# A change to a kernel

A Trainium2 kernel in Tile. Each change is traced through the code before it is run; then its result is given, and at the end why.

## The inputs

From the reference program:

~~~python
kernel_name = 'mk_recurrent_d1_jaxref_r4_6749d9'
~~~

The reference program's inputs, by name, type and shape:

~~~text
L0_attn_x: float32 [8, 512, 512]
L0_attn_Wq: float32 [512, 512]
L0_attn_bq: float32 [512]
L0_attn_Wk: float32 [512, 512]
L0_attn_bk: float32 [512]
L0_attn_Wv: float32 [512, 512]
L0_attn_bv: float32 [512]
L0_attn_Wo: float32 [512, 512]
L0_attn_bo: float32 [512]
L0_ffn_SU_ug: float32 [512]
L0_ffn_SU_dp: float32 [2048]
L0_ffn_Wscale_ug: float32 [4096]
L0_ffn_Wscale_dp: float32 [512]
L0_ffn_W_up: float32 [2048, 512]
L0_ffn_W_gate: float32 [2048, 512]
L0_ffn_W_down: float32 [512, 2048]
~~~

## The kernel

This version passes the check below.

~~~python
from contextlib import ExitStack, contextmanager
import concourse.bass as bass
import concourse.tile as tile
from concourse import mybir
from concourse.masks import make_identity
from concourse._compat import with_exitstack
F32 = mybir.dt.float32
AF = mybir.ActivationFunctionType
ALU = mybir.AluOpType
PSUM = bass.MemoryType.PSUM
DRAM = bass.MemoryType.DRAM
P1, P2, P7, P3, P4, P5, P6 = range(7)
@with_exitstack
def kernel_body(
    ctx: ExitStack,
    tc: tile.TileContext,
    x: bass.AP,
    wq_t: bass.AP,
    wk_t: bass.AP,
    wv_t: bass.AP,
    wo_t: bass.AP,
    wup_t: bass.AP,
    wgate_t: bass.AP,
    wdown_t: bass.AP,
    cols: bass.AP,
    bo: bass.AP,
    wscale_dp: bass.AP,
    out: bass.AP,
):
    nc = tc.nc
    P = 128
    B, L, D = x.shape
    FF = wup_t.shape[1]
    KD = D // P
    NT = L // P
    NF = FF // P
    NG = NF // 2
    NU = NG // 2
    H = L // 2
    EPS = 1e-5
    QSCALE = 32 ** -0.5
    const = ctx.enter_context(tc.tile_pool(name="const", bufs=1))
    xop = ctx.enter_context(tc.tile_pool(name="xop", bufs=1))
    xip = ctx.enter_context(tc.tile_pool(name="xip", bufs=1))
    hop = ctx.enter_context(tc.tile_pool(name="hop", bufs=2))
    wpool = ctx.enter_context(tc.tile_pool(name="wpool", bufs=4))
    xin = ctx.enter_context(tc.tile_pool(name="xin", bufs=1))
    t8 = ctx.enter_context(tc.tile_pool(name="t8", bufs=6))
    snap = ctx.enter_context(tc.tile_pool(name="snap", bufs=6))
    small = ctx.enter_context(tc.tile_pool(name="small", bufs=2))
    ps = ctx.enter_context(tc.tile_pool(name="ps", bufs=2, space=PSUM))
    dram = ctx.enter_context(tc.tile_pool(name="dram", bufs=1, space=DRAM))
    @contextmanager
    def background(behind=150):
        at = tc.cur_priority
        tc.cur_priority = at + behind
        yield
        tc.cur_priority = at
    cols_sb = const.tile([P, cols.shape[1]], F32, tag="cols", name="cols_sb")
    offs = {}
    at = 0
    for name, n in (
        ("bq", KD), ("bk", KD), ("bv", KD), ("su_ug", KD),
        ("su_dp", NF), ("w_up", NF), ("w_gate", NF),
    ):
        offs[name] = at
        at += n
    def col(name, i, n=1):
        return cols_sb[:, offs[name] + i : offs[name] + i + n]
    bo_r = const.tile([P, D], F32, tag="bo_r", name="bo_r")
    wsc_r = const.tile([P, P], F32, tag="wsc_r", name="wsc_r")
    ident = const.tile([P, P], F32, tag="ident", name="ident")
    had = const.tile([P, P], F32, tag="had", name="had")
    ones = const.tile([P, 1], F32, tag="ones", name="ones")
    su_ug = const.tile([P, KD], F32, tag="su_ug", name="su_ug")
    su_dp = const.tile([P, NF], F32, tag="su_dp", name="su_dp")
    def load_x(b, t=None, parts=1):
        if t is None:
            t = xin.tile([P, 3, 7, P], F32, tag="x", name=f"x_{b}")
            t = t.rearrange("p c s e -> p (c s e)")[:, : NT * D].rearrange("p (n d) -> p n d", n=NT)
        n = NT // parts
        for i in range(0, NT, n):
            nc.sync.dma_start(
                t[:, i : i + n], x[b, i * P : (i + n) * P, :].rearrange("(n p) d -> p n d", p=P)
            )
        return t
    def layernorm(b, xt, parts=1):
        n = NT // parts
        for i in range(0, NT, n):
            mv = small.tile([P, n, 2], F32, tag="mv", name=f"mv_{b}_{i}")
            for t in range(n):
                st = small.tile([P, 6], F32, tag="st", name=f"st_{b}_{i}_{t}")
                nc.vector.bn_stats(st, xt[:, i + t, :])
                nc.vector.bn_aggr(mv[:, t, :], st)
            rstd = small.tile([P, n], F32, tag="rstd", name=f"rstd_{b}_{i}")
            nc.vector.tensor_scalar(rstd, mv[:, :, 1], EPS, None, ALU.add)
            nc.scalar.activation(rstd, rstd, AF.Sqrt)
            nc.vector.reciprocal(rstd, rstd)
            for t in range(n):
                nc.vector.tensor_scalar(
                    xt[:, i + t, :], xt[:, i + t, :], mv[:, t, 0:1], rstd[:, t : t + 1],
                    ALU.subtract, ALU.mult,
                )
    def new_x(p, pool):
        return pool.tile([P, 7, 4, H], F32, tag="h" if pool is hop else "xo", name=f"xo_{p}")
    def new_inner(p):
        return xip.tile([P, 7, 3, H], F32, tag="xi", name=f"xi_{p}")
    def transposed(b, xt, xo):
        s = b % 2
        for t in range(NT):
            pt = ps.tile([P, KD, P], F32, tag="t", name=f"pt_{b}_{t}")
            for c in range(KD):
                nc.tensor.transpose(pt[:, c, :], xt[:, t, c * P : (c + 1) * P], ident)
            q = 2 * (t // 2)
            o = xo[:, :, q : q + 2, t % 2 * P : t % 2 * P + P]
            if s == 0:
                nc.scalar.copy(o[:, P1 : P2 + 1], pt.rearrange("p (h j) t -> p h j t", h=2))
            else:
                b12, b22 = pt[:, 0:2], pt[:, 2:4]
                nc.scalar.copy(o[:, P3], b22)
                nc.vector.tensor_tensor(o[:, P5], b12, o[:, P1], ALU.subtract)
                nc.vector.tensor_tensor(o[:, P6], b22, o[:, P5], ALU.subtract)
                nc.vector.tensor_tensor(o[:, P7], o[:, P3], b12, ALU.subtract)
        if s == 1:
            o = xo
            nc.vector.tensor_tensor(o[:, P4], o[:, P2], o[:, P6], ALU.subtract)
    def inner_tokens(xo, xi):
        nc.vector.tensor_tensor(xi[:, :, P5 - P4], xo[:, :, P7], xo[:, :, P1], ALU.subtract)
        nc.vector.tensor_tensor(xi[:, :, P6 - P4], xo[:, :, P3], xi[:, :, P5 - P4], ALU.subtract)
        nc.vector.tensor_tensor(xi[:, :, 0], xo[:, :, P2], xi[:, :, P6 - P4], ALU.subtract)
    def inner_t3(xo, factors):
        for i in factors:
            nc.vector.tensor_tensor(xo[:, i, P7], xo[:, i, P3], xo[:, i, P7], ALU.subtract)
    def inner_factor(xo, xi, i):
        return lambda k: xo[:, i, k] if k < P4 else xi[:, i, k - P4]
    def encode_tokens(eng, o):
        eng.tensor_tensor(o[..., P5, :], o[..., P7, :], o[..., P1, :], ALU.subtract)
        eng.tensor_tensor(o[..., P6, :], o[..., P3, :], o[..., P5, :], ALU.subtract)
        eng.tensor_tensor(o[..., P4, :], o[..., P2, :], o[..., P6, :], ALU.subtract)
        eng.tensor_tensor(o[..., P7, :], o[..., P3, :], o[..., P7, :], ALU.subtract)
    def encode_weights(eng, w):
        w = w.rearrange("p j s e -> p s j e") if len(w.shape) == 4 else w
        eng.tensor_tensor(w[:, P5], w[:, P7], w[:, P4], ALU.add)
        eng.tensor_tensor(w[:, P6], w[:, P5], w[:, P1], ALU.subtract)
        eng.tensor_tensor(w[:, P3], w[:, P2], w[:, P6], ALU.subtract)
        eng.tensor_tensor(w[:, P7], w[:, P1], w[:, P7], ALU.subtract)
    kept = {}
    inner = {}
    def new_w(name):
        return wpool.tile([P, 2, 7, P], F32, tag="w", name=f"w_{name}")
    def keep_w(name, w):
        d = dram.tile([P, 2 * 7 * P], F32, tag=f"d_{name}", name=f"d_{name}")
        nc.sync.dma_start(d, w.rearrange("p j s e -> p (j s e)"))
        kept[name] = d
        return w
    def stream_w(name):
        w = new_w("%s_%s" % (name[0], name[1] if type(name[1]) is int else "%d_%d" % name[1]))
        if name[0] == "gu":
            u, i = name[1]
            nc.sync.dma_start(w, inner[u][:, i])
        elif name[0] == "down":
            h, i = name[1]
            w = by_factor(w, 4)
            nc.sync.dma_start(w, wd[h][:, i])
        else:
            nc.sync.dma_start(flat(w), kept["%s_%d" % name])
            if name[0] == "o":
                w = by_factor(w)
        return w
    def raw_w(name, src, n0, dn, step, c0, dc):
        w = new_w(name)
        for a in range(2):
            tiles = src[:, c0 + a * dc : c0 + a * dc + P].rearrange("(n p) e -> p n e", p=P)
            for b in range(2):
                n = n0 + b * dn
                place = (P1, P2, P7, P4)[2 * a + b]
                nc.sync.dma_start(w[:, :, place, :], tiles[:, n : n + step + 1 : step])
        return w
    def flat(w):
        return w.rearrange("p j s e -> p (j s e)")
    def by_factor(w, n=1):
        w = flat(w) if len(w.shape) == 4 else w
        w = w[:, : 7 * n * 2 * P] if n == 1 else w[:, : n * 2 * P]
        return w.rearrange("p (s e) -> p s e", e=2 * P)
    def rows_w(w, src, n0, dn):
        for a in range(2):
            for b in range(2):
                n = n0 + b * dn
                nc.sync.dma_start(
                    w[:, (P1, P2, P7, P4)[2 * a + b]], src[n * P : (n + 1) * P, a * 2 * P : (a + 1) * 2 * P]
                )
    wd = [dram.tile([P, 7, 4, 2 * P], F32, tag=f"d_down_{h}", name=f"d_down_{h}") for h in range(2)]
    def down_w(u, j):
        t = t8.tile([P, 2, 7, P], F32, tag="t", name=f"wd_{u}_{j}")
        w = by_factor(t)
        rows_w(w, wd_f, u + NU * j, NG)
        def encode():
            encode_weights(nc.vector, w)
            nc.sync.dma_start(wd[u // 2][:, :, 2 * (u % 2) + j], w)
        at(8, encode)
    def inner_w(m, u, w0, w1):
        if u not in inner:
            inner[u] = dram.tile([P, 7, 2, 7, P], F32, tag=f"d_gu_{u}", name=f"d_gu_{u}")
        d = inner[u][:, :, ("gate", "up").index(m)]
        def store(c, t):
            nc.sync.dma_start(d[:, :, c, :], t)
        store(P1, w0[:, 0])
        store(P2, w0[:, 1])
        store(P4, w1[:, 1])
        t = xin.tile([P, 3, 7, P], F32, tag="x", name=f"s_{m}_{u}")
        nc.vector.tensor_tensor(t[:, 0], w1[:, 0], w1[:, 1], ALU.add)
        store(P5, t[:, 0])
        nc.vector.tensor_tensor(t[:, 1], t[:, 0], w0[:, 0], ALU.subtract)
        store(P6, t[:, 1])
        nc.vector.tensor_tensor(t[:, 2], w0[:, 1], t[:, 1], ALU.subtract)
        store(P3, t[:, 2])
        def s3():
            with background():
                nc.vector.tensor_tensor(t[:, 0], w0[:, 0], w1[:, 0], ALU.subtract)
                store(P7, t[:, 0])
        at(7, s3)
    agenda = []
    now = [0, 0]
    def at(place, fn):
        agenda.append((now[0] + place, now[1], fn))
        now[1] += 1
    def advance(n):
        end = now[0] + n
        while agenda and min(agenda)[0] < end:
            step = min(agenda, key=lambda e: e[:2])
            agenda.remove(step)
            now[0] = max(now[0], step[0])
            step[2]()
        now[0] = end
    def drain():
        advance(max([0] + [e[0] + 1 - now[0] for e in agenda]))
    def bank(tag, name, n):
        return ps.tile([P, n, L // n], F32, tag=tag, bufs={"px": 3, "py": 1, "pz": 2}[tag], name=f"{tag}_{name}")
    def group(name, ws, rhs, dst, then, bias=(None, None)):
        n = len(ws)
        u = n
        def product(p, i, first):
            for k in range(n):
                r = rhs(k, i)
                nc.tensor.matmul(
                    p.rearrange("p a t -> p (a t)") if len(r.shape) == 2 else p, ws[k][:, i, :], r,
                    start=(first and k == 0), stop=(k == n - 1), skip_group_check=True,
                )
        def snapshot(what, i):
            s = snap.tile([P, L], F32, tag="s", name=f"{what}_{name}")
            b = bias[min(i, 1)]
            p = px.rearrange("p a t -> p (a t)")
            if b is None:
                nc.scalar.copy(s, p)
            else:
                nc.scalar.activation(s, p, AF.Identity, bias=b)
            return s
        def output(i, s, p):
            nc.vector.tensor_tensor(dst[i], s, p.rearrange("p a t -> p (a t)"), ALU.add)
        px, py, pz = (bank(t, name, 2) for t in ("px", "py", "pz"))
        sums = {}
        def p1():
            product(px, P1, True)
            sums["a"] = snapshot("sa", 0)
        def p2():
            product(py, P2, True)
            output(0, sums["a"], py)
        def p6():
            product(px, P6, False)
            sums["b"] = snapshot("sb", 1)
        def p7():
            product(pz, P7, True)
        def p5():
            product(px, P5, False)
            sums["c"] = snapshot("sc", 2)
            output(2, sums["c"], pz)
        def p3():
            product(px, P3, False)
        def p4():
            product(pz, P4, False)
            output(1, sums["b"], pz)
            then(px.rearrange("p a t -> p (a t)"))
        at(0, p1)
        at(u, p2)
        at(3 * u, p6)
        at(5 * u, p7)
        at(6 * u, p5)
        at(9 * u, p3)
        at(11 * u, p4)
        advance(7 * u)
        between()
    def token_groups(name, n, tok, wts, dst, add=None, early=None, done=None):
        px, py, pz = {}, {}, {}
        sums, ws = {}, {}
        def product(p, i, g, first, ks=None):
            if i not in ws:
                ws[i] = wts(i)
            for k in ks or range(n):
                t = tok(k, i)
                for c in range(2):
                    nc.tensor.matmul(
                        p[:, c], t[:, (2 * g + c) * P : (2 * g + c + 1) * P], ws[i](k),
                        start=(first and k == 0 and c == 0), stop=(k == n - 1), skip_group_check=True,
                    )
        def read(what, o, a, s, g):
            if o is None:
                o = snap.tile([P, 2, 2 * P], F32, tag="s", name=f"{what}_{name}_{g}")
            if add is None:
                nc.scalar.copy(o, px[g])
            else:
                nc.vector.tensor_tensor(o, px[g], add(a, s, g), ALU.add)
            return o
        def output(o, p, a, s, g):
            nc.vector.tensor_tensor(dst(a, s, g), o, p, ALU.add)
            if done:
                done(a, s, g)
        def p1(g, ks=None):
            if g not in px:
                px[g] = bank("px", f"{name}_{g}", 2)
            product(px[g], P1, g, True, ks)
            if ks is None or n - 1 in ks:
                sums["a", g] = read("sa", None, 0, 0, g)
        def p7(g, ks=None):
            if g not in pz:
                pz[g] = bank("pz", f"{name}_{g}", 2)
            product(pz[g], P7, g, True, ks)
        def p2(g):
            py[g] = bank("py", f"{name}_{g}", 2)
            product(py[g], P2, g, True)
            output(sums["a", g], py[g], 0, 0, g)
        def p6(g):
            product(px[g], P6, g, False)
            sums["b", g] = read("sb", None, 1, 0, g)
        def p5(g):
            product(px[g], P5, g, False)
            s = read("sc", None, 1, 1, g)
            output(s, pz[g], 1, 1, g)
        def p3(g):
            product(px[g], P3, g, False)
            read("", dst(0, 1, g), 0, 1, g)
            if done:
                done(0, 1, g)
        def p4(g):
            product(pz[g], P4, g, False)
            output(sums["b", g], pz[g], 1, 0, g)
        steps = [(p, g) for p in (p1, p7) for g in range(2)]
        place = 0
        if early:
            a, b = range(early), range(early, n)
            for p, g in steps:
                at(place, lambda p=p, g=g: p(g, a))
                place += early
            place = max([place] + [e[0] - now[0] for e in agenda])
            for p, g in steps:
                at(place, lambda p=p, g=g: p(g, b))
                place += n - early
            steps = []
        steps += [(p2, 0), (p6, 0), (p2, 1), (p6, 1)]
        steps += [(p, g) for p in (p5, p3, p4) for g in range(2)]
        for p, g in steps:
            at(place, lambda p=p, g=g: p(g))
            place += n
        advance(place)
        between()
    def block_product(name, w, x, out, add, done):
        px, py, pz = (bank(t, name, 2) for t in ("px", "py", "pz"))
        sums = {}
        def product(p, i, first):
            for lane in range(2):
                nc.tensor.matmul(
                    p[:, lane], w[:, lane, i, :], x(i),
                    start=(first and lane == 0), stop=True, skip_group_check=True,
                )
        def read(what, m, q):
            s = snap.tile([P, 2, H], F32, tag="s", name=f"{what}_{name}")
            if add is None:
                nc.scalar.copy(s, px)
            else:
                nc.vector.tensor_tensor(s, px, add[:, m, :, q], ALU.add)
            return s
        def p1():
            product(px, P1, True)
            sums["a"] = read("sa", 0, 0)
        def p2():
            product(py, P2, True)
            nc.vector.tensor_tensor(out[:, 0, :, 0], sums["a"], py, ALU.add)
        def p7():
            product(pz, P7, True)
        def p6():
            product(px, P6, False)
            sums["b"] = read("sb", 1, 0)
        def p5():
            product(px, P5, False)
            sums["c"] = read("sc", 1, 1)
            nc.vector.tensor_tensor(out[:, 1, :, 1], sums["c"], pz, ALU.add)
        def p3():
            product(px, P3, False)
            if add is None:
                nc.scalar.copy(out[:, 0, :, 1], px)
            else:
                nc.vector.tensor_tensor(out[:, 0, :, 1], px, add[:, 0, :, 1], ALU.add)
        def p4():
            product(pz, P4, False)
            nc.vector.tensor_tensor(out[:, 1, :, 0], sums["b"], pz, ALU.add)
            if done:
                done()
        for place, fn in ((0, p1), (2, p2), (3, p7), (4, p6), (8, p5), (12, p3), (13, p4)):
            at(place, fn)
        advance(7)
    def x_rhs(xo):
        return lambda k, i: xo[:, i, k : k + 3 : 2, :]
    def attention(p, xo, get_w, behind):
        n = iter(range(6))
        co = hop.tile([P, 2, 7, L], F32, tag="h", name=f"co_{p}")
        def project(m, g, then):
            w = get_w(m, g)
            r = t8.tile([P, 2, 2, L], F32, tag="t", name=f"{m}_{p}_{g}")
            b = (col("b" + m, g), col("b" + m, g + 2))
            def whole(px):
                nc.scalar.activation(r[:, 0, 1], px, AF.Identity, bias=b[0])
                then(r)
            group(
                f"{m}_{p}_{g}", [w[:, 0], w[:, 1]], x_rhs(xo),
                (r[:, 0, 0], r[:, 1, 0], r[:, 1, 1]), whole, b,
            )
            behind.get(next(n), lambda: None)()
        def elu_plus_one(r, name):
            neg = t8.tile([P, 2, 2, L], F32, tag="t", name=f"neg_{name}")
            for h in range(2):
                nc.scalar.activation(neg[:, h], r[:, h], AF.Relu, scale=-1.0)
                nc.scalar.activation(neg[:, h], neg[:, h], AF.Exp, scale=-1.0)
                nc.vector.scalar_tensor_tensor(r[:, h], r[:, h], 1.0, neg[:, h], ALU.add, ALU.max)
        def heads(g):
            phi = {}
            def with_k(k):
                phi["k"] = k
                elu_plus_one(k, f"k_{p}_{g}")
            def with_v(v):
                k = phi["k"]
                for h in range(2):
                    nc.gpsimd.tensor_tensor(v[:, h], v[:, h], k[:, h], ALU.mult)
                    for s in range(2):
                        nc.vector.tensor_tensor_scan(
                            k[:, h, s], ones.to_broadcast([P, L]), v[:, h, s], 0.0, ALU.mult, ALU.add
                        )
            def with_q(q):
                k = phi["k"]
                elu_plus_one(q, f"q_{p}_{g}")
                for h in range(2):
                    nc.vector.scalar_tensor_tensor(
                        co[:, g, h : h + 3 : 2, :], k[:, h], QSCALE, q[:, h], ALU.mult, ALU.mult
                    )
                encode_tokens(nc.gpsimd, co[:, g])
            project("k", g, with_k)
            project("v", g, with_v)
            project("q", g, with_q)
        for g in range(2):
            heads(g)
        return co
    def put_by(name, t):
        d = dram.tile([P, NT * D], F32, tag=f"d_{name}", name=f"d_{name}")
        nc.sync.dma_start(d, t.rearrange("p n d -> p (n d)"))
        kept[name] = d
    def fetch(name):
        t = t8.tile([P, NT, D], F32, tag="t", name=name)
        nc.sync.dma_start(t.rearrange("p n d -> p (n d)"), kept[name])
        return t
    def block(t, a, g):
        return t[:, 2 * g : 2 * g + 2, a * 2 * P : (a + 1) * 2 * P]
    def project_out(p, co, get_w):
        ws = [get_w("o", k) for k in range(2)]
        r = [t8.tile([P, NT, D], F32, tag="t", name=f"o_{p}_{s}") for s in range(2)]
        def bias(a, s, g):
            return bo_r[:, a * 2 * P : (a + 1) * 2 * P].unsqueeze(1).to_broadcast([P, 2, 2 * P])
        token_groups(
            f"o_{p}", 2, lambda k, i: co[:, k, i, :], lambda i: lambda k: ws[k][:, i],
            lambda a, s, g: block(r[s], a, g), bias,
        )
        for s in range(2):
            put_by(f"s_{p}_{s}", r[s])
    def gate(p, f, xo, get_w):
        w = get_w("gate", f)
        g = t8.tile([P, 2, 2, L], F32, tag="t", name=f"g_{p}_{f}")
        def with_gate(px):
            nc.scalar.activation(g[:, 0, 0], g[:, 0, 0], AF.Silu, scale=col("w_gate", f))
            nc.scalar.activation(g[:, 0, 1], px, AF.Silu, scale=col("w_gate", f))
            nc.scalar.activation(g[:, 1], g[:, 1], AF.Silu, scale=col("w_gate", f + NG))
        group(
            f"gate_{p}_{f}", [w[:, 0], w[:, 1]], x_rhs(xo),
            (g[:, 0, 0], g[:, 1, 0], g[:, 1, 1]), with_gate,
        )
        return g
    def up(p, f, g, xo, ho, get_w):
        w = get_w("up", f)
        r = t8.tile([P, 2, 2, L], F32, tag="t", name=f"u_{p}_{f}")
        def with_up(px):
            nc.gpsimd.tensor_tensor(ho[:, P1], g[:, 0, 0], r[:, 0, 0], ALU.mult)
            nc.vector.tensor_tensor(ho[:, P7], g[:, 0, 1], px, ALU.mult)
            nc.gpsimd.tensor_tensor(ho[:, P2 : P3 + 1 : 2], g[:, 1], r[:, 1], ALU.mult)
            encode_tokens(nc.gpsimd, ho)
        group(
            f"up_{p}_{f}", [w[:, 0], w[:, 1]], x_rhs(xo),
            (r[:, 0, 0], r[:, 1, 0], r[:, 1, 1]), with_up,
        )
    def hidden_unit(p, u, x, ho, get_w, last):
        def new(name):
            return t8.tile([P, 2, 2, 2, H], F32, tag="t", name=f"{name}_{p}_{u}")
        def outer(i, out, add=None, done=None):
            w = get_w("gu", (u, i))
            block_product(f"gu_{p}_{u}_{i}", w, x(i), out, add, done)
        def whole(t, lane):
            return t[:, :, lane].rearrange("p m q t -> p m (q t)")
        def sub(eng, c, a, b):
            eng.tensor_tensor(ho[:, :, c], ho[:, :, a], ho[:, :, b], ALU.subtract)
        def gated(t, a, s, eng):
            g = whole(t, 0)
            for m in range(2):
                nc.scalar.activation(g[:, m], g[:, m], AF.Silu, scale=col("w_gate", u + m * NU + a * NG))
            eng.tensor_tensor(ho[:, :, (P1, P7, P2, P3)[2 * a + s]], g, whole(t, 1), ALU.mult)
        eng = nc.vector if last else nc.gpsimd
        ra, rv, ru1 = new("a"), new("v"), new("u1")
        rest = {}
        def with_u1():
            rest["u3"] = r = new("u3")
            for m in range(2):
                nc.gpsimd.tensor_tensor(r[:, m], ru1[:, m], rv[:, m], ALU.add)
        def with_r():
            for m in range(2):
                nc.gpsimd.tensor_tensor(rv[:, m], rv[:, m], rr[:, m], ALU.add)
            gated(rv, 1, 1, nc.gpsimd)
        def with_c12():
            gated(rest["u3"], 0, 1, eng)
            sub(eng, P5, P7, P1)
            sub(eng, P6, P3, P5)
            sub(eng, P7, P3, P7)
        def with_c21():
            gated(ru1, 1, 0, eng)
            sub(eng, P4, P2, P6)
        outer(P1, ra)
        outer(P5, rv)
        outer(P6, ru1, ra, with_u1)
        outer(P2, ra, ra, lambda: gated(ra, 0, 0, nc.gpsimd))
        rr = new("r")
        outer(P7, rr, ru1, with_r)
        while "u3" not in rest:
            advance(1)
        outer(P3, rest["u3"], rest["u3"], with_c12)
        outer(P4, ru1, rr, with_c21)
    def down(p, half, hos, get_w, ds=None, ss=None, ys=None):
        if half == 0:
            ds = [t8.tile([P, NT, D], F32, tag="t", name=f"dn_{p}_{s}") for s in range(2)]
        parts = {}
        def gated(a, s, g):
            d, r, y = (block(t[s], a, g) for t in (ds, ss, ys))
            nc.scalar.activation(d, d, AF.Silu)
            last = p == B // 2 - 1 and (a, s) == (1, 0)
            (nc.vector if last else nc.gpsimd).tensor_tensor(r, r, d, ALU.mult)
            nc.vector.tensor_tensor(y, y, r, ALU.add)
            parts[s, g] = parts.get((s, g), 0) + 1
            if parts[s, g] == 2:
                nc.sync.dma_start(
                    out[2 * p + s, 2 * g * P : (2 * g + 2) * P].rearrange("(n p) d -> p n d", p=P),
                    ys[s][:, 2 * g : 2 * g + 2],
                )
        def wts(i):
            w = get_w("down", (half, i))
            return lambda k: w[:, k]
        def at_ds(a, s, g):
            return block(ds[s], a, g)
        token_groups(
            f"dn_{p}_{half}", 4, lambda k, i: hos[k // 2][:, k % 2, i, :], wts, at_ds,
            at_ds if half else None, 3 if p == 0 else 2, gated if half else None,
        )
        if half == 0:
            for s in range(2):
                put_by(f"d_{p}_{s}", ds[s])
    def load_y(p, s):
        y = t8.tile([P, NT, D], F32, tag="t", name=f"y_{p}_{s}")
        nc.sync.dma_start(y, x[2 * p + s].rearrange("(n p) d -> p n d", p=P))
        return y
    def butterfly(eng, dst, src, h):
        s = src.rearrange("p (a t h) e -> p a t h e", t=2, h=h)
        d = dst.rearrange("p (a t h) e -> p a t h e", t=2, h=h)
        eng.tensor_tensor(d[:, :, 0], s[:, :, 0], s[:, :, 1], ALU.add)
        eng.tensor_tensor(d[:, :, 1], s[:, :, 0], s[:, :, 1], ALU.subtract)
    def folded_w(name, src, f):
        w = raw_w(f"{name}_{f}", src, 0, 2, 1, f * P, NG * P)
        places = (slice(P1, P7 + 1, 2), slice(P2, P4 + 1, 3))
        rs = []
        def butterflies():
            t = t8.tile([P, 2, 2, 2, 2, P], F32, tag="t", name=f"r_{name}_{f}")
            r2, r = t[:, 0], t[:, 1]
            rs.append(r)
            a, b = (w[:, :, place, :] for place in places)
            nc.vector.tensor_tensor(r2[:, 0], a, b, ALU.add)
            nc.vector.tensor_tensor(r2[:, 1], a, b, ALU.subtract)
            nc.vector.tensor_tensor(r[:, :, 0], r2[:, :, 0], r2[:, :, 1], ALU.add)
            nc.vector.tensor_tensor(r[:, :, 1], r2[:, :, 0], r2[:, :, 1], ALU.subtract)
        def fold():
            for b in range(2):
                p = ps.tile([P, 2, 2, P], F32, tag="t", name=f"pw_{name}_{f}_{b}")
                tc.keep_in_program_order(
                    nc.tensor.matmul(
                        p.rearrange("p j a e -> p (j a e)"), had,
                        rs[0][:, b].rearrange("p j a e -> p (j a e)"), start=True, stop=True,
                    )
                )
                for j in range(2):
                    nc.scalar.activation(
                        w[:, j, places[b], :], p[:, j], AF.Copy, scale=su_ug[:, 2 * b + j : 2 * b + j + 1]
                    )
            encode_weights(nc.vector, w)
            folded[name, f] = w
            if f >= NU:
                with background():
                    inner_w(name, f - NU, folded[name, f - NU], w)
        return w, [(10, butterflies), (5, fold)]
    folded = {}
    wd_f = dram.tile([FF, D], F32, tag="wd_f", name="wd_f")
    def down_tiles(rs):
        n = NF * P
        r = [rs[:, i * n : (i + 1) * n].rearrange("p (c e) -> p c e", c=NF) for i in range(2)]
        return r + [rs[:, 2 * n : 2 * n + n // 2].rearrange("p (c e) -> p c e", c=NF)]
    def load_down(o, rs):
        r = rs[o % 2]
        nc.sync.dma_start(r, wdown_t[:, o * P : (o + 1) * P].rearrange("(c p) e -> p c e", p=P))
        nc.sync.dma_start(wsc_r, wscale_dp[o * P : (o + 1) * P].partition_broadcast(P))
    def butterflies_down(o, rs):
        r, r2 = rs[o % 2], rs[2]
        nc.vector.tensor_tensor(r, r, wsc_r.unsqueeze(1).to_broadcast([P, NF, P]), ALU.mult)
        for e in range(2):
            half = r[:, :, e * P // 2 : (e + 1) * P // 2]
            butterfly(nc.vector, r2, half, 8)
            butterfly(nc.vector, half, r2, 4)
            butterfly(nc.vector, r2, half, 2)
            butterfly(nc.vector, half, r2, 1)
        return r
    def fold_down(o, r):
        for a in range(NF // 4):
            p = ps.tile([P, 4, P], F32, tag="t", name=f"pwd_{o}_{a}")
            tc.keep_in_program_order(
                nc.tensor.matmul(
                    p.rearrange("p c e -> p (c e)"), had,
                    r[:, 4 * a : 4 * a + 4].rearrange("p c e -> p (c e)"), start=True, stop=True,
                )
            )
            for c in range(4):
                nc.scalar.activation(
                    r[:, 4 * a + c], p[:, c], AF.Copy, scale=su_dp[:, 4 * a + c : 4 * a + c + 1]
                )
        nc.sync.dma_start(wd_f[:, o * P : (o + 1) * P].rearrange("(c p) e -> p c e", p=P), r)
    sources = {"q": wq_t, "k": wk_t, "v": wv_t}
    def first_w(m, g):
        if m == "gate":
            return folded_w(m, wgate_t, g)
        if m == "up":
            return folded_w(m, wup_t, g)
        name, eng = f"{m}_{g}", nc.gpsimd
        if m == "o":
            t = new_w(name)
            w = by_factor(t)
            rows_w(w, wo_t, g, 2)
        else:
            t = w = raw_w(name, sources[m], 0, 2, 1, g * P, 2 * P)
        def encode():
            encode_weights(eng, w)
            keep_w(name, t)
        return w, [(5, encode)]
    def later_w(m, g):
        return stream_w((m, g)), []
    queue = []
    def list_attention(first, p, between=()):
        keys = [(m, g) for g in range(2) for m in ("k", "v", "q")]
        queue.extend((first, *key) for key in keys[:1] + list(between) + keys[1:])
    def list_ffn(first, out_first, out):
        o = [(out_first, "o", g) for g in range(2)] if out else []
        for u in range(NU):
            if first:
                keys = [(True, m, f) for m in ("gate", "up") for f in (u, u + NU)]
                keys[2:2] = o
            else:
                keys = [(False, "gu", (u, i)) for i in (P1, P5, P6, P2, P7, P3, P4)] + o
            o = []
            queue.extend(keys)
            if u % 2:
                queue.extend((False, "down", (u // 2, i)) for i in (P1, P7, P2, P6, P5, P3, P4))
    list_attention(True, 0)
    list_attention(False, 1, [("o", 0), ("o", 1)])
    queue[7:9] = [(True, "o", 0), (True, "o", 1)]
    list_ffn(True, False, True)
    list_ffn(False, False, False)
    for p in range(2, B // 2):
        list_attention(False, p)
        list_ffn(False, False, True)
    ahead = []
    def ask(n):
        while queue and len(ahead) < n:
            first, m, g = queue.pop(0)
            w, steps = (first_w if first else later_w)(m, g)
            ahead.append({"key": (m, g), "w": w, "steps": steps, "traced": 0, "asked": 0, "place": 0})
    def step_of(e):
        def step():
            if e["traced"] < len(e["steps"]):
                e["traced"] += 1
                e["steps"][e["traced"] - 1][1]()
        return step
    def get_w(m, g):
        ask(3)
        e = ahead.pop(0)
        w = e["w"]
        assert e["key"] == (m, g), (e["key"], m, g)
        for _ in e["steps"]:
            step_of(e)()
        for i, e in enumerate(ahead):
            left = i > 0 and e["key"][0] != "o"
            while e["asked"] < len(e["steps"]) - left:
                e["place"] = max(now[0] + e["steps"][e["asked"]][0], e["place"] + 4)
                at(e["place"] - now[0], step_of(e))
                e["asked"] += 1
        return w
    xs = [load_x(b, t8.tile([P, NT, D], F32, tag="t", name=f"x_{b}"), parts=2) for b in range(2)]
    nc.scalar.dma_start(cols_sb, cols)
    nc.scalar.dma_start(bo_r, bo.partition_broadcast(P))
    make_identity(nc, ident)
    had2 = t8.tile([P, P], F32, tag="t", name="had2")
    src = ident
    for i in range(7):
        dst = had if i % 2 == 0 else had2
        s = src.rearrange("p (a t h) -> p a t h", t=2, h=1 << i)
        d = dst.rearrange("p (a t h) -> p a t h", t=2, h=1 << i)
        nc.gpsimd.tensor_tensor(d[:, :, 0, :], s[:, :, 0, :], s[:, :, 1, :], ALU.add)
        nc.gpsimd.tensor_tensor(d[:, :, 1, :], s[:, :, 0, :], s[:, :, 1, :], ALU.subtract)
        src = dst
    x0 = new_x(0, hop)
    for b in range(2):
        layernorm(b, xs[b], parts=2)
        transposed(b, xs[b], x0)
    nc.vector.memset(ones, 1.0)
    nc.vector.tensor_scalar(su_ug, col("su_ug", 0, KD), D ** -0.5, None, ALU.mult)
    nc.vector.scalar_tensor_tensor(
        su_dp, col("su_dp", 0, NF), FF ** -0.5, col("w_up", 0, NF), ALU.mult, ALU.mult
    )
    rs = down_tiles(xip.tile([P, 7 * 3 * H], F32, tag="xi", name="rd"))
    rd = {}
    groups = [0]
    plan = {}
    for o, (n, a, b) in enumerate(((0, 1, 3), (3, 5, 7), (6, 8, 10), (9, 11, 13))):
        plan.setdefault(n, []).append(lambda o=o: load_down(o, rs))
        plan.setdefault(a, []).append(lambda o=o: rd.update({o: butterflies_down(o, rs)}))
        plan.setdefault(b, []).append(lambda o=o: fold_down(o, rd[o]))
    for n, u, j in ((14, 0, 0), (15, 0, 1), (15, 1, 0), (16, 1, 1), (22, 2, 0), (23, 2, 1), (24, 3, 0), (25, 3, 1)):
        plan.setdefault(n, []).append(lambda u=u, j=j: down_w(u, j))
    def between():
        for step in plan.pop(groups[0], []):
            with background():
                step()
        groups[0] += 1
    def tokens(b, xo):
        t = load_x(b)
        layernorm(b, t)
        transposed(b, t, xo)
    def ffn(p, xo, xi, first, co, after):
        hos = []
        for u in range(NU):
            if first:
                gs = [gate(p, f, xo, get_w) for f in (u, u + NU)]
                if u == 0 and co is not None:
                    project_out(p, co, get_w)
                ho = hop.tile([P, 2, 7, L], F32, tag="h", name=f"ho_{p}_{u}")
                for m in range(2):
                    up(p, u + m * NU, gs[m], xo, ho[:, m], get_w)
            else:
                ho = hop.tile([P, 2, 7, L], F32, tag="h", name=f"ho_{p}_{u}")
                hidden_unit(p, u, lambda i: inner_factor(xo, xi, i), ho, get_w, u % 2 == 1)
                if u == 0 and co is not None:
                    project_out(p, co, get_w)
            hos.append(ho)
            if u == 1:
                down(p, 0, hos, get_w)
                hos = []
            after.get(u, lambda: None)()
        ds, ss = [], []
        for s in range(2):
            ds.append(fetch(f"d_{p}_{s}"))
            ss.append(fetch(f"s_{p}_{s}"))
        ys = [load_y(p, s) for s in range(2)]
        down(p, 1, hos, get_w, ds, ss, ys)
        drain()
    held = {}
    def load_next(p):
        held["x"] = [load_x(2 * p + s) for s in range(2)]
        for s in range(2):
            layernorm(2 * p + s, held["x"][s])
    def transpose_next(p):
        held["xo"] = new_x(p, xop)
        for s in range(2):
            transposed(2 * p + s, held["x"][s], held["xo"])
    d_x0 = dram.tile([P, 7 * 4 * H], F32, tag="d_x0", name="d_x0")
    def put_x0():
        nc.sync.dma_start(d_x0, x0.rearrange("p i k t -> p (i k t)"))
    def fetch_x0():
        held["xo"] = xo = new_x(0, xop)
        nc.sync.dma_start(xo.rearrange("p i k t -> p (i k t)"), d_x0)
        held["xi"] = xi = new_inner(0)
        with background():
            inner_tokens(xo, xi)
            inner_t3(xo, range(7))
    x1 = new_x(1, xop)
    def next_tokens(b):
        with background(40):
            tokens(b, x1)
    co0 = attention(0, x0, get_w, {0: lambda: next_tokens(2), 1: put_x0, 2: lambda: next_tokens(3)})
    co1 = attention(1, x1, get_w, {0: lambda: project_out(0, co0, get_w)})
    ffn(1, x1, None, True, co1, {3: fetch_x0})
    ffn(0, held["xo"], held["xi"], False, None, {2: lambda: load_next(2), 3: lambda: transpose_next(2)})
    for p in range(2, B // 2):
        xo, xi = held["xo"], new_inner(p)
        with background():
            inner_tokens(xo, xi)
        co = attention(p, xo, get_w, {})
        inner_t3(xo, (P1, P5, P6, P2, P7))
        at(9, lambda: inner_t3(xo, (P3, P4)))
        more = p + 1 < B // 2
        ffn(
            p, xo, xi, False, co,
            {2: lambda: load_next(p + 1), 3: lambda: transpose_next(p + 1)} if more else {},
        )
_OUT = (8, 512, 512)
def kernel(**inputs):
    import numpy as np
    import concourse.bacc as bacc
    from concourse.bass_utils import run_bass_kernel_spmd
    a = {k[3:]: np.asarray(v) for k, v in inputs.items()}
    def columns(v):
        return v.reshape(-1, 128).T
    laid = {
        "x": a["attn_x"],
        "wq_t": a["attn_Wq"].T,
        "wk_t": a["attn_Wk"].T,
        "wv_t": a["attn_Wv"].T,
        "wo_t": a["attn_Wo"].T,
        "wup_t": a["ffn_W_up"].T,
        "wgate_t": a["ffn_W_gate"].T,
        "wdown_t": a["ffn_W_down"].T,
        "cols": np.concatenate(
            [
                columns(a[n])
                for n in (
                    "attn_bq", "attn_bk", "attn_bv", "ffn_SU_ug", "ffn_SU_dp", "ffn_Wscale_ug",
                )
            ],
            axis=1,
        ),
        "bo": a["attn_bo"],
        "wscale_dp": a["ffn_Wscale_dp"],
    }
    nc = bacc.Bacc("TRN2", target_bir_lowering=False, num_devices=1)
    arrays, args = {}, []
    for name, v in laid.items():
        v = np.ascontiguousarray(v)
        arrays[f"in_{name}_dram"] = v
        args.append(
            nc.dram_tensor(f"in_{name}_dram", v.shape, mybir.dt.from_np(v.dtype), kind="ExternalInput").ap()
        )
    args.append(nc.dram_tensor("out_0_dram", _OUT, F32, kind="ExternalOutput").ap())
    with tile.TileContext(nc) as tc:
        kernel_body(tc, *args)
    r = run_bass_kernel_spmd(nc, [arrays], core_ids=[0])
    return r.results[0]["out_0_dram"]
~~~

## The check

Each version is built for the chip and then run in the instruction-level simulator with its race detector on. The run must end, and the outputs must be finite and agree with the reference within bounds. A version can fail by a data race, a semaphore race, a deadlock, NaN or inf, wrong values, a read of memory that it has not written, or a refusal by the build. The simulator fills memory that was never written with NaN and refuses most reads of bytes that still belong to an earlier tile. Tile gives a tile its slot at its first write; tiles of one tag take their slots in the order in which the code first writes them, while other ready work may be reordered; a deadlock over slots is found when the kernel is built.

## Change 1, to the kernel above

~~~diff
--- before.py
+++ after.py
@@ -236,7 +236,7 @@
         advance(max([0] + [e[0] + 1 - now[0] for e in agenda]))
     def bank(tag, name, n):
         return ps.tile([P, n, L // n], F32, tag=tag, bufs={"px": 3, "py": 1, "pz": 2}[tag], name=f"{tag}_{name}")
-    def group(name, ws, rhs, dst, then, bias=(None, None)):
+    def group(name, ws, rhs, dst, at_x, then, bias=(None, None)):
         n = len(ws)
         u = n
         def product(p, i, first):
@@ -276,17 +276,18 @@
             output(2, sums["c"], pz)
         def p3():
             product(px, P3, False)
+            at_x(px.rearrange("p a t -> p (a t)"))
         def p4():
             product(pz, P4, False)
             output(1, sums["b"], pz)
-            then(px.rearrange("p a t -> p (a t)"))
+            then()
         at(0, p1)
         at(u, p2)
         at(3 * u, p6)
         at(5 * u, p7)
         at(6 * u, p5)
-        at(9 * u, p3)
-        at(11 * u, p4)
+        at(11 * u, p3)
+        at(16 * u, p4)
         advance(7 * u)
         between()
     def token_groups(name, n, tok, wts, dst, add=None, early=None, done=None):
@@ -418,10 +419,9 @@
             b = (col("b" + m, g), col("b" + m, g + 2))
             def whole(px):
                 nc.scalar.activation(r[:, 0, 1], px, AF.Identity, bias=b[0])
-                then(r)
             group(
                 f"{m}_{p}_{g}", [w[:, 0], w[:, 1]], x_rhs(xo),
-                (r[:, 0, 0], r[:, 1, 0], r[:, 1, 1]), whole, b,
+                (r[:, 0, 0], r[:, 1, 0], r[:, 1, 1]), whole, lambda: then(r), b,
             )
             behind.get(next(n), lambda: None)()
         def elu_plus_one(r, name):
@@ -481,26 +481,28 @@
     def gate(p, f, xo, get_w):
         w = get_w("gate", f)
         g = t8.tile([P, 2, 2, L], F32, tag="t", name=f"g_{p}_{f}")
-        def with_gate(px):
+        def at_x(px):
+            nc.scalar.activation(g[:, 0, 1], px, AF.Silu, scale=col("w_gate", f))
+        def with_gate():
             nc.scalar.activation(g[:, 0, 0], g[:, 0, 0], AF.Silu, scale=col("w_gate", f))
-            nc.scalar.activation(g[:, 0, 1], px, AF.Silu, scale=col("w_gate", f))
             nc.scalar.activation(g[:, 1], g[:, 1], AF.Silu, scale=col("w_gate", f + NG))
         group(
             f"gate_{p}_{f}", [w[:, 0], w[:, 1]], x_rhs(xo),
-            (g[:, 0, 0], g[:, 1, 0], g[:, 1, 1]), with_gate,
+            (g[:, 0, 0], g[:, 1, 0], g[:, 1, 1]), at_x, with_gate,
         )
         return g
     def up(p, f, g, xo, ho, get_w):
         w = get_w("up", f)
         r = t8.tile([P, 2, 2, L], F32, tag="t", name=f"u_{p}_{f}")
-        def with_up(px):
+        def at_x(px):
+            nc.vector.tensor_tensor(ho[:, P7], g[:, 0, 1], px, ALU.mult)
+        def with_up():
             nc.gpsimd.tensor_tensor(ho[:, P1], g[:, 0, 0], r[:, 0, 0], ALU.mult)
-            nc.vector.tensor_tensor(ho[:, P7], g[:, 0, 1], px, ALU.mult)
             nc.gpsimd.tensor_tensor(ho[:, P2 : P3 + 1 : 2], g[:, 1], r[:, 1], ALU.mult)
             encode_tokens(nc.gpsimd, ho)
         group(
             f"up_{p}_{f}", [w[:, 0], w[:, 1]], x_rhs(xo),
-            (r[:, 0, 0], r[:, 1, 0], r[:, 1, 1]), with_up,
+            (r[:, 0, 0], r[:, 1, 0], r[:, 1, 1]), at_x, with_up,
         )
     def hidden_unit(p, u, x, ho, get_w, last):
         def new(name):
@@ -569,7 +571,7 @@
             return block(ds[s], a, g)
         token_groups(
             f"dn_{p}_{half}", 4, lambda k, i: hos[k // 2][:, k % 2, i, :], wts, at_ds,
-            at_ds if half else None, 3 if p == 0 else 2, gated if half else None,
+            at_ds if half else None, 2, gated if half else None,
         )
         if half == 0:
             for s in range(2):
@@ -614,7 +616,7 @@
             if f >= NU:
                 with background():
                     inner_w(name, f - NU, folded[name, f - NU], w)
-        return w, [(10, butterflies), (5, fold)]
+        return w, [(12, butterflies), (6, fold)]
     folded = {}
     wd_f = dram.tile([FF, D], F32, tag="wd_f", name="wd_f")
     def down_tiles(rs):
@@ -671,7 +673,7 @@
     queue = []
     def list_attention(first, p, between=()):
         keys = [(m, g) for g in range(2) for m in ("k", "v", "q")]
-        queue.extend((first, *key) for key in keys[:1] + list(between) + keys[1:])
+        queue.extend((first, *key) for key in keys[:2] + list(between) + keys[2:])
     def list_ffn(first, out_first, out):
         o = [(out_first, "o", g) for g in range(2)] if out else []
         for u in range(NU):
@@ -686,7 +688,7 @@
                 queue.extend((False, "down", (u // 2, i)) for i in (P1, P7, P2, P6, P5, P3, P4))
     list_attention(True, 0)
     list_attention(False, 1, [("o", 0), ("o", 1)])
-    queue[7:9] = [(True, "o", 0), (True, "o", 1)]
+    queue[8:10] = [(True, "o", 0), (True, "o", 1)]
     list_ffn(True, False, True)
     list_ffn(False, False, False)
     for p in range(2, B // 2):
@@ -744,11 +746,11 @@
     rd = {}
     groups = [0]
     plan = {}
-    for o, (n, a, b) in enumerate(((0, 1, 3), (3, 5, 7), (6, 8, 10), (9, 11, 13))):
+    for o, (n, a, b) in enumerate(((1, 4, 6), (4, 7, 9), (7, 10, 12), (10, 13, 15))):
         plan.setdefault(n, []).append(lambda o=o: load_down(o, rs))
         plan.setdefault(a, []).append(lambda o=o: rd.update({o: butterflies_down(o, rs)}))
         plan.setdefault(b, []).append(lambda o=o: fold_down(o, rd[o]))
-    for n, u, j in ((14, 0, 0), (15, 0, 1), (15, 1, 0), (16, 1, 1), (22, 2, 0), (23, 2, 1), (24, 3, 0), (25, 3, 1)):
+    for n, u, j in ((16, 0, 0), (16, 0, 1), (17, 1, 0), (18, 1, 1), (22, 2, 0), (23, 2, 1), (24, 3, 0), (25, 3, 1)):
         plan.setdefault(n, []).append(lambda u=u, j=j: down_w(u, j))
     def between():
         for step in plan.pop(groups[0], []):
@@ -800,17 +802,21 @@
         nc.sync.dma_start(d_x0, x0.rearrange("p i k t -> p (i k t)"))
     def fetch_x0():
         held["xo"] = xo = new_x(0, xop)
-        nc.sync.dma_start(xo.rearrange("p i k t -> p (i k t)"), d_x0)
         held["xi"] = xi = new_inner(0)
-        with background():
-            inner_tokens(xo, xi)
-            inner_t3(xo, range(7))
+        d = d_x0.rearrange("p (i k t) -> p i k t", i=7, k=4)
+        def piece(i):
+            nc.sync.dma_start(xo[:, i], d[:, i])
+            with background():
+                inner_tokens(xo[:, i : i + 1], xi[:, i : i + 1])
+                inner_t3(xo, (i,))
+        for n, i in enumerate((P1, P5, P6, P2, P7, P3, P4)):
+            at(6 * n, lambda i=i: piece(i))
     x1 = new_x(1, xop)
     def next_tokens(b):
         with background(40):
             tokens(b, x1)
-    co0 = attention(0, x0, get_w, {0: lambda: next_tokens(2), 1: put_x0, 2: lambda: next_tokens(3)})
-    co1 = attention(1, x1, get_w, {0: lambda: project_out(0, co0, get_w)})
+    co0 = attention(0, x0, get_w, {0: lambda: next_tokens(2), 2: lambda: next_tokens(3), 4: put_x0})
+    co1 = attention(1, x1, get_w, {1: lambda: project_out(0, co0, get_w)})
     ffn(1, x1, None, True, co1, {3: fetch_x0})
     ffn(0, held["xo"], held["xi"], False, None, {2: lambda: load_next(2), 3: lambda: transpose_next(2)})
     for p in range(2, B // 2):
@@ -819,7 +825,7 @@
             inner_tokens(xo, xi)
         co = attention(p, xo, get_w, {})
         inner_t3(xo, (P1, P5, P6, P2, P7))
-        at(9, lambda: inner_t3(xo, (P3, P4)))
+        at(20, lambda: inner_t3(xo, (P3, P4)))
         more = p + 1 < B // 2
         ffn(
             p, xo, xi, False, co,
~~~

### Trace

1. The diff, in order.
- `group` gains `at_x`, called in `p3` on `px`. `then()` takes no argument. `p3` moves from 9u to 11u and `p4` from 11u to 16u, so with u=2 to places 22 and 32.
- `project`, `gate` and `up` split their callbacks.
- `down` uses `early`=2 for every p.
- `folded_w` steps become 12 and 6.
- `list_attention` and `queue[8:10]` move the "o" weights one key later.
- `plan` indices for `load_down`, `butterflies_down`, `fold_down` and `down_w` shift.
- `fetch_x0` becomes seven pieces at 6n (DRAM `d_x0`, tags "xo" and "xi").
- `put_x0` moves to behind 4 and `project_out(0)` to behind 1.
- `inner_t3` for P3 and P4 moves to place 20.

2. PSUM tags. px 3 + py 1 + pz 2 + t 2 = 8 banks of 2 KiB, which is the 8 banks that the Trainium skill's PSUM page gives. A group advances 14. px is opened at 0, 14, 28 and last read in `p3` at 22. pz is opened at 10, 24, 38 and last used in `p4` at 32, before 38. Steady groups never trace a third pz, or a fourth px, ahead of the release.

3. Does `px` change between `p3` and its old read in `p4`? The chain P1, P6, P5, P3 ends in `p3`, and `at_x` reads directly after it. `p4` writes only pz. In `up`, `ho[:, P7]` is written by vector from one PSUM operand and one SBUF operand, which is legal. `encode_tokens` reads it in `with_up`, traced later. Its `g[:, 0, 1]` comes from the gate's `at_x` (place 22 of the gate), while up's `p3` comes at 28+22=50. The other gate halves are ready at 32 and 46, and the two `with_up` calls run at 60 and 74. Each reader is traced after its writer.

4. Attention. `with_k`, `with_v` and `with_q` run at 32, 46 and 60, so `phi["k"]` exists. The last `with_q` is pending by 18 after attention returns. `project_out(0, co0)` starts after two groups, at 28. In `ffn(1)` two gates also give 28, and `hidden_unit` gives 49. All exceed 18, so `co` is complete.

5. Weight queue. For attention 1 the list is k0, v0, o0, o1, q0 and so on, after six keys of attention 0. Indices 8 and 9 are exactly o0 and o1. `project_out` asks for them after k0 and v0, so the assertion in `get_w` holds. Those weights are first versions whose `encode` runs at the latest in `get_w`. `keep_w` stores "o_0" and "o_1" before the later streams.

6. wpool has 4 slots. Weight n+2 is loaded at the start of group n and takes the slot of n-2, whose last matmul is traced at place 4 of group n. Could that be a cycle? The matmul uses a pz already open and needs nothing from n+2; the butterflies read n+2 only at place 12. Steady groups clear.

7. The tight place is `project_out(1)`, with gate_0 at 0, gate_4 at 14 and `project_out` at 28. Gate_4's `p4` is at 46. `p7` for g=1 is traced at 34 and needs a pz slot held by gate_4. The up_0 butterflies are at 40 and its fold at max(34, 44)=44. up_4's butterflies at 40 need gate_4's weight slot, also released at 46. t8 first-write order is o_1_0 (36), r_up_0 (40), r_up_4 (40), o_1_1 (44), which with g_1_0 and g_1_4 makes 6 slots. Gate_4's `p4` writes an existing pz and existing g, so no tile dependency leads back.

8. The fold at 44 is wrapped in `tc.keep_in_program_order`. If that call held every TensorE instruction on both sides in place, `p7` g=1 (34) would have to precede the fold, and the fold would precede `p4` (46), whose release `p7` needs: a cycle. The definition is left out. If it orders only the pinned matmuls, or ties one to its neighbours, the preceding one is `p6` g=1 at 42, which needs only px. The printed lines do not establish the stronger meaning, so this stays a risk.

9. `down` with early=2 reads only k=0 and 1, from `hos[0]`, complete since the previous unit. The late parts are placed at the maximum of the agenda, after up's `p4` at +18. In the waiting stretch from `p7` g=1 at +6 to +18 the queue yields only "down" weights without steps, so no fold falls there.

10. `fold_down` groups. Attention 1 is groups 6, 7, then `project_out` 8, then 9 to 12; gates are 13 and 14, o is 15, ups 16 and 17. Folds at 6, 9, 12 and 15 follow butterflies at 4, 7, 10 and 13. `rs[o % 2]` is reused with its earlier reads already traced. `wd_f` is complete at 15 and `down_w` starts at 16. Units 0 and 1 are stored by group 19, and `down` reads them at group 22.

11. t8 around groups 16 to 18: g_1_0, g_1_4, u_1_0, r_gate_1, wd_0_0 and wd_0_1 fill six at 70. u_1_4 (72) waits for the fold at 76 or the encodes at 78, neither of which needs u_1_4. At 86 g_1_1 waits for up_0's `with_up` at 88 in the same way. Both waits end.

12. `fetch_x0`. Piece 0 writes the xop slot still read by up's `p3` and `p4` at +8 and +18. The new tile waits for x1's release, and those matmuls need nothing from it. The pieces cover i=0 to 6 once each, `xi` slices match, and `d` views 7·4·H columns. All of them run before `ffn(0)`. `put_x0` after group 4 reads an unchanged x0, before co1 needs that hop slot.

13. `inner_t3` after attention. Pending are v's `p4` at +4 reading factor P4, q's `p3` at +8 reading factor P3 and `p4` at +18 reading factor P4. The immediate call leaves all three alone, and place 20 follows all three. `hidden_unit` first reads factor P3 from its sixth product, after 35. No stale factor is read.

14. Weighing. Data order, banks and queue keys close. The riskiest new access is the third pz request at 34 ahead of its release at 46, closed by `p4` needing only tiles already open, unless the pinned fold at 44 intervenes. A pass is expected, with a slot deadlock at build as the main alternative.

Verdict before the run: it passes the check (chance of passing: 62 in 100).

### Result

The version passed the check. It also gave the right result on a Trainium2 chip.

## Why change 1 passed

A near version read memory that it had not written, or went out of bounds:

~~~text
RuntimeError: Attempt to read data for sbuf tensor co_0_245 (id: 36) accessed memory that's uninitialized
~~~

From that version to this one:

~~~diff
--- before.py
+++ after.py
@@ -572,5 +572,5 @@
         token_groups(
             f"dn_{p}_{half}", 4, lambda k, i: hos[k // 2][:, k % 2, i, :], wts, at_ds,
-            at_ds if half else None, 3 if p == 0 else 2, gated if half else None,
+            at_ds if half else None, 2, gated if half else None,
         )
         if half == 0:
@@ -674,5 +674,5 @@
     def list_attention(first, p, between=()):
         keys = [(m, g) for g in range(2) for m in ("k", "v", "q")]
-        queue.extend((first, *key) for key in keys[:1] + list(between) + keys[1:])
+        queue.extend((first, *key) for key in keys[:2] + list(between) + keys[2:])
     def list_ffn(first, out_first, out):
         o = [(out_first, "o", g) for g in range(2)] if out else []
@@ -689,5 +689,5 @@
     list_attention(True, 0)
     list_attention(False, 1, [("o", 0), ("o", 1)])
-    queue[7:9] = [(True, "o", 0), (True, "o", 1)]
+    queue[8:10] = [(True, "o", 0), (True, "o", 1)]
     list_ffn(True, False, True)
     list_ffn(False, False, False)
@@ -817,5 +817,5 @@
             tokens(b, x1)
     co0 = attention(0, x0, get_w, {0: lambda: next_tokens(2), 2: lambda: next_tokens(3), 4: put_x0})
-    co1 = attention(1, x1, get_w, {0: lambda: project_out(0, co0, get_w)})
+    co1 = attention(1, x1, get_w, {1: lambda: project_out(0, co0, get_w)})
     ffn(1, x1, None, True, co1, {3: fetch_x0})
     ffn(0, held["xo"], held["xi"], False, None, {2: lambda: load_next(2), 3: lambda: transpose_next(2)})
@@ -826,5 +826,5 @@
         co = attention(p, xo, get_w, {})
         inner_t3(xo, (P1, P5, P6, P2, P7))
-        at(9, lambda: inner_t3(xo, (P3, P4)))
+        at(20, lambda: inner_t3(xo, (P3, P4)))
         more = p + 1 < B // 2
         ffn(
~~~

The easiest break was `project_out(0, co0, get_w)` reading `co` before the last `with_q` wrote it. With u=2, `at(16 * u, p4)` puts `p4`, and so `then()`, at 32. The group advances only 14, so attention 0 ends with its last `with_q` pending at +18. That callback writes `co[:, 1]`.

The key `1: lambda: project_out(0, co0, get_w)` starts the projection after two groups, at 28, so the writer is traced first. The order of the callbacks comes from the code: Tile can order a read only behind a write that is already traced.

The near version has the same `p4` but key 0, so the projection starts at 14. `product(px[g], P1, g, True, ks)` runs over both k, and k=1 reads `co[:, 1, P1]` four places before its writer. The message names `co_0_245` as uninitialized, which fits. The old kernel used key 0 safely: `p4` at 11u=22 left the callback at +8, below 14.

The moved "o" keys, `keys[:2]` and `queue[8:10]`, match the later call, so `assert e["key"] == (m, g)` holds.

The trace in hindsight. The forecast was right. Step 4 decided it: `with_q` at +18 against `project_out` at 28, and 28 or 49 in the later uses. Recounted, these numbers hold, as do the queue indices 8 and 9 in step 5 and the places 22, 32, 34, 44 and 46 in steps 2, 7 and 8. One number in step 10 is off: `get_w` asks three keys ahead, so the first "down" weight is streamed from `wd[0]` at the start of group 20, not at group 22. The stores end in group 19, so the order still holds, by less than the step says. Step 14 ranked the third pz request as the riskiest access, while the near version broke at the place that step 4 closed. Step 8 rested on `tc.keep_in_program_order`, whose definition is not printed; the build's success shows that the feared cycle does not arise here, without showing what the call orders.

To carry over. When a change delays a group's final callback beyond the group's advance, compare the remaining delay with the start place of every consumer of what that callback writes, and check that the weight queue moved with any consumer that was shifted.
